# A change to a kernel

A Trainium2 kernel in raw Bass. Each change is traced through the code before it is run; then its result is given, and at the end why.

## The inputs

From the reference program:

~~~python
kernel_name = 'mk_seq_postln_d1_jaxref_r4_80e6c5'
~~~

The reference program's inputs, by name, type and shape:

~~~text
L0_attn_x: float32 [2, 2048, 256]
L0_attn_Wqkv: float32 [768, 256]
L0_attn_bqkv: float32 [768]
L0_attn_Wproj: float32 [256, 256]
L0_attn_bproj: float32 [256]
L0_attn_scale: float32 []
L0_ffn_w_fc: float32 [1024, 256]
L0_ffn_b_fc: float32 [1024]
L0_ffn_w_proj: float32 [256, 1024]
L0_ffn_b_proj: float32 [256]
~~~

## The kernel

This version passes the check below. Parts that the changes do not touch are left out, as marked.

~~~python
from contextlib import ExitStack
import concourse.bass as bass
from concourse import mybir
F32 = mybir.dt.float32
BF16 = mybir.dt.bfloat16
U32 = mybir.dt.uint32
ALU = mybir.AluOpType
ACT = mybir.ActivationFunctionType
AX_X = mybir.AxisListType.X
P = 128
HEADS = 16
LN_EPS = 1e-5
DEN_EPS = 1e-3
BLOCK_K = 32
MANTISSA = 3
EXPONENT_BITS = 0x7F800000
TINY = 2.0 ** -126
ROUNDER = 1.5 * 2.0 ** (23 - MANTISSA)
def wait(engine, sem, value):
    if isinstance(value, int) and value <= 0:
        return
    engine.wait_ge(sem, value)
def block_kernel(nc, x, Wqkv, bqkv, Wproj, bproj, scale, w_fc, b_fc, w_pr, b_pr, out):
    BATCH, T, C = x.shape
    HID = w_fc.shape[0]
    CC = C // P
    TILES = 4
    TOK = TILES * P
    ROUNDS = T // TOK
    CHUNKS = BATCH * ROUNDS
    E = 3 * C // P
    HC = HID // P
    HALF = HID // 2
    HD = C // HEADS
    HPC = P // HD
    XB = C // BLOCK_K
    HB = HID // BLOCK_K
    WARM_UP = 20
    assert BATCH == 2 and CC == 2 and E == 6 and HALF == 512 and TOK == 512
    x_d = x.rearrange("b (r t p) c -> b r p t c", t=TILES, p=P)
    out_d = out.rearrange("b (r t p) c -> b r p t c", t=TILES, p=P)
    with ExitStack() as ctx:
        def sb(name, shape, dt=F32):
            return ctx.enter_context(nc.sbuf_tensor(name, shape, dt))
        def bank(name):
            return ctx.enter_context(nc.psum_tensor(name, [P, 512], F32))
        def sem(name):
            return ctx.enter_context(nc.semaphore(name))
        ident = sb("ident", [P, P])
        ident16 = sb("ident16", [P, P], BF16)
# ... lines 51 to 70 left out
        b_pr_all = sb("b_pr_all", [P, C])
        x_sb = sb("x_sb", [P, 2, TILES, C])
        xT = sb("xT", [P, CC, TOK])
        expz = sb("expz", [P, 2, CC, TOK])
        qf = sb("qf", [P, CC, TOK])
        kf = sb("kf", [P, CC, TOK])
        kv = sb("kv", [P, CC, TOK])
        ksum = sb("ksum", [P, BATCH, CC, TOK])
        kvsum = sb("kvsum", [P, BATCH, CC, TOK])
        qk = sb("qk", [P, CC, TOK])
        num = sb("num", [P, CC, TOK])
        y = sb("y", [P, CC, TOK])
        ones_row = sb("ones_row", [P, TOK])
        den = sb("den", [P, TILES * HEADS])
        rec = sb("rec", [P, TILES, HEADS])
# ... lines 86 to 95 left out
        x_round = sb("x_round", [P, TILES * C])
        xq = sb("xq", [P, TILES, C], BF16)
        xqT = sb("xqT", [P, CC, TOK], BF16)
        h = sb("h", [P, TILES, HID])
        h_amax = sb("h_amax", [P, TILES, HB])
        h_round = sb("h_round", [P, 2, HID])
        hq = sb("hq", [P, TILES, HID], BF16)
        hT = sb("hT", [P, 2, HC, P], BF16)
        r2 = sb("r2", [P, TILES, C])
        w_fc_sb = h[:, 0:2].rearrange("p t n -> p (t n)").rearrange("p (e c) -> p e c", c=C)
        w_pr_sb = h[:, 2:4]
        w_round = h_round[:, :, :].rearrange("p t n -> p (t n)")
        w_q = [hq[:, 2 * n:2 * n + 2].rearrange("p t n -> p (t n)") for n in range(2)]
        stats2 = sb("stats2", [P, TILES, 6])
        mv2 = sb("mv2", [P, 4, TILES])
# ... lines 111 to 113 left out
        shift2 = sb("shift2", [P, TILES])
        o_sb = sb("o_sb", [P, TILES, C])
        abank = [bank(f"abank{i}") for i in range(2)]
        bbank = [bank(f"bbank{i}") for i in range(2)]
        hbank = [bank(f"hbank{i}") for i in range(2)]
        tbank = bank("tbank")
        dbank = bank("dbank")
        t16 = tbank[:, :].bitcast(BF16)
        down_ps = dbank[:, 0:C]
        den_ps = bbank[0][:, 0:TILES * HEADS]
        s_x = [sem(f"x_loaded{b}") for b in range(2)]
        s_wqk, s_wv, s_wproj, s_wfc, s_wpr = sem("wqk_loaded"), sem("wv_loaded"), sem("wproj_loaded"), sem("wfc_loaded"), sem("wpr_loaded")
        s_scale, s_bqkv, s_bias = sem("scale_loaded"), sem("bqkv_loaded"), sem("b_fc_loaded")
        s_brow_bc = sem("bproj_b_pr_loaded")
        s_out = sem("out_stored")
        s_ofree = sem("out_buffer_free")
        s_id = sem("ident_ready")
        s_half = sem("minus_half_ready")
        s_zb = sem("zbias_ready")
        s_wT_ps = sem("weights_transposed")
        s_wT = sem("weightsT_ready")
        s_w_amax, s_w_exp, s_w_magic, s_w_round, s_wq = sem("w_amax_done"), sem("w_exponent_done"), sem("w_rounder_ready"), sem("w_rounded"), sem("w_quantised")
        s_w16_ps, s_w16 = sem("wq_transposed"), sem("wqT_ready")
# ... lines 137 to 163 left out
        s_rs1 = sem("rstd1_ready")
        s_sh1 = sem("shift1_ready")
        s_x1 = sem("x1_ready")
        s_xamax, s_xexp, s_xmagic = sem("x_amax_done"), sem("x_exponent_done"), sem("x_rounder_ready")
        s_xround = sem("x_rounded")
        s_xq = sem("xq_ready")
        s_xqT_ps, s_xqT = sem("xqT_in_psum"), sem("xqT_ready")
        s_h_ps = sem("h_in_psum")
        s_h = sem("h_ready")
        s_hamax, s_hexp, s_hmagic = sem("h_amax_done"), sem("h_exponent_done"), sem("h_rounder_ready")
        s_hround = sem("h_rounded")
        s_hq = sem("hq_ready")
        s_hT_ps, s_hT = sem("hT_in_psum"), sem("hT_ready")
        s_down = sem("down_in_psum")
        s_r2 = sem("residual2_ready")
        s_st2 = sem("stats2_ready")
        s_mv2 = sem("mean_var2_ready")
        s_ve2 = sem("vareps2_ready")
        s_rs2 = sem("rstd2_ready")
# ... lines 183 to 186 left out
        def run(engine, step):
            with engine.Fori(0, ROUNDS - 1) as i:
                step((2 * i + 2, 0), (2 * i + 1, 1), (2 * i, 0))
                step((2 * i + 3, 1), (2 * i + 2, 0), (2 * i + 1, 1))
        @block.sync
        def _(sp):
            Wqkv_d = Wqkv.rearrange("(e p) c -> p e c", p=P)
            sp.dma_start(x_sb[:, 0], x_d[0, 0]).then_inc(s_x[0], 16)
            sp.dma_start(Wqkv_sb[:, 0:4], Wqkv_d[:, 0:4]).then_inc(s_wqk, 16)
            sp.dma_start(Wqkv_sb[:, 4:6], Wqkv_d[:, 4:6]).then_inc(s_wv, 16)
            sp.dma_start(w_fc_sb, w_fc.rearrange("(e p) c -> p e c", p=P)).then_inc(s_wfc, 16)
            sp.dma_start(w_pr_sb, w_pr.rearrange("(e p) c -> p e c", p=P)).then_inc(s_wpr, 16)
            sp.dma_start(x_sb[:, 1], x_d[1, 0]).then_inc(s_x[1], 16)
            def load(S, b, R):
                wait(sp, s_r1, 2 * S - 2)
                sp.dma_start(x_sb[:, b], x_d[b, bass.ds(R, 1)].rearrange("o p t c -> (o p) t c")).then_inc(s_x[b], 16)
            def store(S, b, R):
                wait(sp, s_o, S + 1)
                sp.dma_start(out_d[b, bass.ds(R, 1)].rearrange("o p t c -> (o p) t c"), o_sb[:, :, :]).then_inc(s_out, 16)
                wait(sp, s_out, 16 * S + 16)
                sp.sem_inc(s_ofree, 1)
            sp.wait_ge(s_bsplit, 5)
            for r in range(3):
                sp.dma_start(b_fc_rows[r:r + 1, :], b_part[:, r]).then_inc(s_brow, 16)
            sp.sem_inc(s_ofree, 1)
            load(2, 0, 1)
            with sp.Fori(0, ROUNDS - 2) as i:
                load(2 * i + 3, 1, i + 1)
                store(2 * i, 0, i)
                load(2 * i + 4, 0, i + 2)
                store(2 * i + 1, 1, i)
            load(CHUNKS - 1, 1, ROUNDS - 1)
            for n in range(CHUNKS - 4, CHUNKS - 1):
                store(n, n % 2, n // 2)
            for t in range(TILES):
                sp.wait_ge(s_o_last, t + 1)
                sp.dma_start(out_d[1, ROUNDS - 1, :, t], o_sb[:, t]).then_inc(s_out, 16)
            sp.wait_ge(s_out, 16 * (CHUNKS - 1 + TILES))
        @block.gpsimd
        def _(pool):
# ... lines 227 to 232 left out
            def feature_q(n, c):
                wait(pool, s_aq, 2 * n + c + 1)
                nc.gpsimd.tensor_tensor(qf[:, c], qf[:, c], expz[:, 0, c], ALU.add).then_inc(s_f[0], 1)
            def add_bproj(n, b):
                wait(pool, s_xT_ps, 2 * n + 2)
                if isinstance(n, int) and n == 0:
                    pool.wait_ge(s_brow_bc, 32)
                nc.gpsimd.tensor_tensor(x_sb[:, b], x_sb[:, b], bproj_all[:, :].unsqueeze(1).broadcast_to([P, TILES, C]),
                                        ALU.add).then_inc(s_xb, 1)
            def add_b_pr(n, b):
                nc.gpsimd.tensor_tensor(x1[:, b], x1[:, b], b_pr_all[:, :].unsqueeze(1).broadcast_to([P, TILES, C]),
                                        ALU.add).then_inc(s_x1b, 1)
            def q_times_ksum(n, b, c):
                wait(pool, s_f[0], 2 * n + c + 1)
                wait(pool, s_ksum, 2 * n + c + 1)
                nc.gpsimd.tensor_tensor(qk[:, c], qf[:, c], ksum[:, b, c], ALU.mult).then_inc(s_qk, 1)
            def q_times_kvsum(n, b, c):
                wait(pool, s_kvsum, 2 * n + c + 1)
                nc.gpsimd.tensor_tensor(num[:, c], qf[:, c], kvsum[:, b, c], ALU.mult).then_inc(s_num, 1)
            def scale_shift(S, vareps, rstd, negmean, shift, s_ve, s_rs, s_sh):
                wait(pool, s_ve, S + 1)
                nc.gpsimd.tensor_tensor(rstd[:, :], vareps[:, :], minus_half[:, :], ALU.pow).then_inc(s_rs, 1)
                wait(pool, s_rs, S + 1)
                nc.gpsimd.tensor_tensor(shift[:, :], negmean[:, :], rstd[:, :], ALU.mult).then_inc(s_sh, 1)
            def round_x(S, b):
                wait(pool, s_xmagic, S + 1)
                nc.gpsimd.tensor_tensor(x_round[:, :].rearrange("p (g j) -> p g j", j=BLOCK_K),
                                        x1[:, b].rearrange("p t (g j) -> p (t g) j", j=BLOCK_K),
                                        x_amax[:, :].unsqueeze(2).broadcast_to([P, TILES * XB, BLOCK_K]),
                                        ALU.add).then_inc(s_xround, 1)
            def round_h(S, t):
                wait(pool, s_hmagic, 4 * S + t + 1)
                if t >= 2:
                    wait(pool, s_hq, 4 * S + t - 1)
                nc.gpsimd.tensor_tensor(h_round[:, t % 2].rearrange("p (g j) -> p g j", j=BLOCK_K),
                                        h[:, t].rearrange("p (g j) -> p g j", j=BLOCK_K),
                                        h_amax[:, t].unsqueeze(2).broadcast_to([P, HB, BLOCK_K]),
                                        ALU.add).then_inc(s_hround, 1)
            def round_w(n):
                w = (w_fc_sb, w_pr_sb)[n].rearrange("p e (g j) -> p (e g) j", j=BLOCK_K)
                wait(pool, s_w_magic, n + 1)
                if n == 1:
                    pool.wait_ge(s_wq, 1)
                nc.gpsimd.tensor_tensor(w_round.rearrange("p (g j) -> p g j", j=BLOCK_K), w,
                                        w_amax[:, n].unsqueeze(2).broadcast_to([P, HC * XB, BLOCK_K]),
                                        ALU.add).then_inc(s_w_round, 1)
            def scale_shift_1(n):
                scale_shift(n, vareps1, rstd1, negmean1, shift1, s_ve1, s_rs1, s_sh1)
            def scale_shift_2(n):
                scale_shift(n, vareps2, rstd2, negmean2, shift2, s_ve2, s_rs2, s_sh2)
# ... lines 283 to 343 left out
        def _(act):
            act.dma_start(scale_sb[:, :], scale.rearrange("(o c) -> o c", o=1).broadcast_to([P, 1])).then_inc(s_scale, 16)
            with nc.allow_non_contiguous_dma(reason="768 biases, once"):
                act.dma_start(bqkv_sb[:, :], bqkv.rearrange("(e p) -> p e", p=P)).then_inc(s_bqkv, 16)
            act.dma_start(bproj_all[:, :], bproj.rearrange("(o c) -> o c", o=1).broadcast_to([P, C])).then_inc(s_brow_bc, 16)
            act.dma_start(b_pr_all[:, :], b_pr.rearrange("(o c) -> o c", o=1).broadcast_to([P, C])).then_inc(s_brow_bc, 16)
            act.dma_start(b_cols[:, :], b_fc.rearrange("(p j) -> p j", p=P)).then_inc(s_bias, 16)
            act.dma_start(Wproj_sb[:, :, :], Wproj.rearrange("(e p) c -> p e c", p=P)).then_inc(s_wproj, 16)
            def copy_wqkT(c, ps):
                act.wait_ge(s_scale, 16)
                act.wait_ge(s_wT_ps, c + 1)
                nc.scalar.activation(WqkvT[:, c, 0:2 * C], ps[:, :], ACT.Copy, scale=scale_sb[:, 0:1]).then_inc(s_wT, 1)
            def copy_wvT():
                act.wait_ge(s_wT_ps, 3)
                nc.scalar.copy(WqkvT[:, :, 2 * C:3 * C], bbank[0][:, :].rearrange("p (c n) -> p c n", c=CC)).then_inc(s_wT, 1)
            def copy_xT(n, c, ps):
                wait(act, s_xT_ps, 2 * n + c + 1)
                nc.scalar.copy(xT[:, c], ps[:, :]).then_inc(s_xT, 1)
            def activate(n, a, c, ps):
                row = CC * a + c
                if isinstance(n, int) and n == 0:
                    act.wait_ge(s_zb, 3)
                wait(act, s_qkv[a], 2 * n + c + 1)
                if a == 0:
                    wait(act, s_num, 2 * n + c - 1)
                    nc.scalar.activation(expz[:, a, c], ps[:, :], ACT.Relu, bias=zbias_neg[:, row:row + 1], scale=-1.0).then_inc(s_relu, 1)
                    nc.scalar.activation(qf[:, c], ps[:, :], ACT.Relu, bias=zbias[:, row:row + 1])
                    wait(act, s_relu, 2 * n + c + 1)
                    nc.scalar.activation(expz[:, a, c], expz[:, a, c], ACT.Exp, scale=-1.0).then_inc(s_z[a], 1)
                else:
                    nc.scalar.activation(expz[:, a, c], ps[:, :], ACT.Exp, bias=zbias[:, row:row + 1])
                    nc.scalar.activation(kf[:, c], ps[:, :], ACT.Identity, bias=zbias1[:, row:row + 1]).then_inc(s_z[a], 1)
            def gelu(n, t, half):
                wait(act, s_h_ps, 8 * n + 2 * t + half + 1)
                nc.scalar.activation(h[:, t, half * HALF:(half + 1) * HALF], hbank[half][:, :], ACT.Gelu).then_inc(s_h, 1)
            def copy_xqT(S):
                wait(act, s_xqT_ps, S + 1)
                nc.scalar.copy(xqT[:, :, :].rearrange("p c n -> p (c n)").bitcast(U32), tbank[:, :].bitcast(U32)).then_inc(s_xqT, 1)
            def copy_hT(S, t):
                wait(act, s_hT_ps, 4 * S + t + 1)
                if t >= 2:
                    wait(act, s_down, 4 * S + t - 1)
                nc.scalar.copy(hT[:, t % 2].rearrange("p c n -> p (c n)").bitcast(U32), tbank[:, :].bitcast(U32)).then_inc(s_hT, 1)
            def widen_rec(S):
                wait(act, s_rec, S + 1)
                nc.scalar.copy(rec_wide[:, :, :].rearrange("p t (h d) -> p (t h) d", d=HD),
                               rec[:, :, :].rearrange("p t h -> p (t h)").unsqueeze(2).broadcast_to([P, TILES * HEADS, HD])).then_inc(s_recw, 1)
            def normalise(dst, r, rstd, shift, s_done):
                for t in range(TILES):
                    last = nc.scalar.activation(dst[:, t], r[:, t], ACT.Identity, bias=shift[:, t:t + 1], scale=rstd[:, t:t + 1])
                last.then_inc(s_done, 1)
            def norm_2_last(n):
                wait(act, s_sh2, n + 1)
                wait(act, s_ofree, n + 1)
                for t in range(TILES):
                    nc.scalar.activation(o_sb[:, t], r2[:, t], ACT.Identity, bias=shift2[:, t:t + 1],
                                         scale=rstd2[:, t:t + 1]).then_inc(s_o_last, 1)
            def norm_1(S, b):
                wait(act, s_sh1, S + 1)
                normalise(x1[:, b], r1, rstd1, shift1, s_x1)
            def norm_2(S):
                wait(act, s_sh2, S + 1)
                wait(act, s_ofree, S + 1)
                normalise(o_sb, r2, rstd2, shift2, s_o)
            def copy_wprojT():
                act.wait_ge(s_wT_ps, 4)
                nc.scalar.copy(WprojT[:, :, :], tbank[:, :].rearrange("p (c n) -> p c n", c=CC)).then_inc(s_wT, 1)
            def copy_w_fcT(half):
                act.wait_ge(s_w16_ps, half + 1)
                nc.scalar.copy(w_fcT[:, half].bitcast(U32), hbank[half][:, :].bitcast(U32)).then_inc(s_w16, 1)
            def copy_w_prT(half):
                act.wait_ge(s_w16_ps, half + 3)
                nc.scalar.copy(w_prT[:, half * 4:half * 4 + 4].rearrange("p c n -> p (c n)").bitcast(U32),
                               hbank[half][:, :].bitcast(U32)).then_inc(s_w16, 1)
            copy_wqkT(0, abank[0])
            copy_wqkT(1, abank[1])
# ... lines 420 to 432 left out
            activate(1, 1, 0, abank[0])
            activate(1, 0, 0, abank[0])
            norm_1(0, 0)
            copy_w_prT(0)
            activate(1, 1, 1, abank[1])
            activate(1, 0, 1, abank[0])
            copy_xqT(0)
            copy_w_prT(1)
            gelu(0, 0, 0)
            gelu(0, 0, 1)
            widen_rec(1)
            gelu(0, 1, 0)
            gelu(0, 1, 1)
            def step(A, B, C):
# ... lines 447 to 450 left out
                n, b = C
                gelu(n, 2, 1)
                n, b = A
                copy_xT(n, 1, abank[1])
                n, b = C
                gelu(n, 3, 0)
                copy_hT(n, 0)
                gelu(n, 3, 1)
                n, b = A
                activate(n, 1, 0, abank[0])
                n, b = C
                copy_hT(n, 1)
                n, b = A
                activate(n, 0, 0, abank[1])
                n, b = B
                norm_1(n, b)
                n, b = A
                activate(n, 1, 1, abank[1])
                n, b = C
                copy_hT(n, 2)
                n, b = A
                activate(n, 0, 1, abank[0])
                n, b = C
                copy_hT(n, 3)
                n, b = B
                copy_xqT(n)
                gelu(n, 0, 0)
                gelu(n, 0, 1)
                n, b = A
                widen_rec(n)
                n, b = B
                gelu(n, 1, 0)
                gelu(n, 1, 1)
                n, b = C
                norm_2(n)
            run(act, step)
            gelu(6, 2, 0)
            gelu(6, 2, 1)
            copy_hT(6, 0)
            norm_1(7, 1)
            copy_hT(6, 1)
            gelu(6, 3, 0)
            gelu(6, 3, 1)
            copy_xqT(7)
            gelu(7, 0, 0)
            gelu(7, 0, 1)
            gelu(7, 1, 0)
            gelu(7, 1, 1)
            copy_hT(6, 2)
            gelu(7, 2, 0)
            gelu(7, 2, 1)
            copy_hT(6, 3)
            gelu(7, 3, 0)
            gelu(7, 3, 1)
            copy_hT(7, 0)
            norm_2(6)
            copy_hT(7, 1)
            copy_hT(7, 2)
            copy_hT(7, 3)
            norm_2_last(7)
        @block.vector
        def _(dve):
            nc.vector.memset(ones_row[:, :], 1.0)
            nc.vector.memset(ksum[:, :, :, TOK - 1:TOK], 0.0)
            nc.vector.memset(kvsum[:, :, :, TOK - 1:TOK], 0.0)
            nc.vector.memset(ones3[:, :], 1.0).then_inc(s_masks, 1)
            dve.wait_ge(s_id, 2)
            nc.vector.tensor_copy(ident16[:, :], ident[:, :]).then_inc(s_masks, 1)
            nc.vector.reduce_sum(headmask[:, :], ident[:, :].rearrange("p (h d) -> p h d", d=HD), AX_X).then_inc(s_masks, 1)
            dve.wait_ge(s_scale, 16)
# ... lines 521 to 525 left out
            def split_biases():
                dve.wait_ge(s_bias, 16)
                src = b_cols
                for r in range(3):
                    nc.vector.tensor_copy(b_part[:, r], src[:, :]).then_inc(s_bsplit, 1)
                    if r < 2:
                        dve.wait_ge(s_bsplit, 2 * r + 1)
                        nc.vector.tensor_tensor(b_rest[:, :], src[:, :], b_part[:, r], ALU.subtract).then_inc(s_bsplit, 1)
                        dve.wait_ge(s_bsplit, 2 * r + 2)
                    src = b_rest
            def rounder(amax, s_amax, s_exp, s_magic, n):
                wait(dve, s_amax, n)
                nc.vector.tensor_scalar(amax.bitcast(U32), amax.bitcast(U32), EXPONENT_BITS, None,
                                        ALU.bitwise_and).then_inc(s_exp, 1)
                wait(dve, s_exp, n)
                nc.vector.tensor_scalar(amax, amax, TINY, ROUNDER, ALU.max, ALU.mult).then_inc(s_magic, 1)
            def w_exponents(n):
                w, w_sem = ((w_fc_sb, s_wfc), (w_pr_sb, s_wpr))[n]
                w = w.rearrange("p e (g j) -> p (e g) j", j=BLOCK_K)
                dve.wait_ge(w_sem, 16)
                nc.vector.tensor_reduce(w_amax[:, n], w, AX_X, ALU.max, apply_absolute_value=True).then_inc(s_w_amax, 1)
                rounder(w_amax[:, n], s_w_amax, s_w_exp, s_w_magic, n + 1)
            def quantise_w(n):
                dve.wait_ge(s_w_round, n + 1)
                nc.vector.tensor_tensor(w_q[n].rearrange("p (g j) -> p g j", j=BLOCK_K),
                                        w_round.rearrange("p (g j) -> p g j", j=BLOCK_K),
                                        w_amax[:, n].unsqueeze(2).broadcast_to([P, HC * XB, BLOCK_K]),
                                        ALU.subtract).then_inc(s_wq, 1)
            def feature_k(n, c):
                wait(dve, s_ak, 2 * n + c + 1)
                nc.vector.scalar_tensor_tensor(kf[:, c], expz[:, 1, c], 1.0, kf[:, c], ALU.min, ALU.max).then_inc(s_f[1], 1)
            def multiply_kv(n, c, ps):
                wait(dve, s_kvsum, 2 * n + c - 1)
                wait(dve, s_qkv[2], 2 * n + c + 1)
                wait(dve, s_f[1], 2 * n + c + 1)
                nc.vector.scalar_tensor_tensor(kv[:, c], ps[:, :], bqkv_sb[:, 4 + c:5 + c], kf[:, c], ALU.add, ALU.mult).then_inc(s_kv, 1)
            def sum_k(n, b, c):
                wait(dve, s_f[1], 2 * n + c + 1)
                nc.vector.tensor_tensor_scan(ksum[:, b, c], ones_row[:, :], kf[:, c], ksum[:, b, c, TOK - 1:TOK],
                                             ALU.mult, ALU.add).then_inc(s_ksum, 1)
            def sum_kv(n, b, c):
                wait(dve, s_kv, 2 * n + c + 1)
                nc.vector.tensor_tensor_scan(kvsum[:, b, c], ones_row[:, :], kv[:, c], kvsum[:, b, c, TOK - 1:TOK],
                                             ALU.mult, ALU.add).then_inc(s_kvsum, 1)
            def denominator(S):
                wait(dve, s_den_ps, S + 1)
                nc.vector.tensor_scalar(den[:, :], den_ps, DEN_EPS, None, ALU.max).then_inc(s_den, 1)
                wait(dve, s_den, S + 1)
                nc.vector.reciprocal(rec[:, :, :].rearrange("p t h -> p (t h)"), den[:, :]).then_inc(s_rec, 1)
            def attention_out(n, c):
                wait(dve, s_recb, 2 * n + c + 1)
                wait(dve, s_num, 2 * n + c + 1)
                nc.vector.tensor_tensor(y[:, c], num[:, c], bbank[1 - c][:, :], ALU.mult).then_inc(s_y, 1)
            def residual_1(n, b, g):
                wait(dve, s_xb, n + 1)
                wait(dve, s_proj, 2 * n + g + 1)
                nc.vector.tensor_tensor(r1[:, 2 * g:2 * g + 2].rearrange("p t c -> p (t c)"), bbank[1 - g][:, :],
                                        x_sb[:, b, 2 * g:2 * g + 2].rearrange("p t c -> p (t c)"), ALU.add).then_inc(s_r1, 1)
            def mean_var(S, r, stats, mv, negmean, vareps, s_r, n_r, s_st, s_mv, s_ve):
                wait(dve, s_r, n_r)
# ... lines 586 to 598 left out
            def x_exponents(S, b):
                wait(dve, s_x1, S + 1)
                nc.vector.tensor_reduce(x_amax[:, :], x1[:, b].rearrange("p t (g j) -> p (t g) j", j=BLOCK_K), AX_X,
                                        ALU.max, apply_absolute_value=True).then_inc(s_xamax, 1)
                rounder(x_amax[:, :], s_xamax, s_xexp, s_xmagic, S + 1)
            def quantise_x(S):
                wait(dve, s_xround, S + 1)
                nc.vector.tensor_tensor(xq[:, :, :].rearrange("p t (g j) -> p (t g) j", j=BLOCK_K),
                                        x_round[:, :].rearrange("p (g j) -> p g j", j=BLOCK_K),
                                        x_amax[:, :].unsqueeze(2).broadcast_to([P, TILES * XB, BLOCK_K]),
                                        ALU.subtract).then_inc(s_xq, 1)
            def h_exponents(S, t):
                wait(dve, s_h, 8 * S + 2 * t + 2)
                nc.vector.tensor_reduce(h_amax[:, t], h[:, t].rearrange("p (g j) -> p g j", j=BLOCK_K), AX_X,
                                        ALU.max, apply_absolute_value=True).then_inc(s_hamax, 1)
                rounder(h_amax[:, t], s_hamax, s_hexp, s_hmagic, 4 * S + t + 1)
            def quantise_h(S, t):
                wait(dve, s_hround, 4 * S + t + 1)
                nc.vector.tensor_tensor(hq[:, t].rearrange("p (g j) -> p g j", j=BLOCK_K),
                                        h_round[:, t % 2].rearrange("p (g j) -> p g j", j=BLOCK_K),
                                        h_amax[:, t].unsqueeze(2).broadcast_to([P, HB, BLOCK_K]),
                                        ALU.subtract).then_inc(s_hq, 1)
            def residual_2(S, b, t):
                if t == 0:
                    wait(dve, s_x1b, S + 1)
                if isinstance(S, int) and t == 0:
                    wait(dve, s_o, S)
                wait(dve, s_down, 4 * S + t + 1)
                nc.vector.tensor_tensor(r2[:, t], down_ps, x1[:, b, t], ALU.add).then_inc(s_r2, 1)
            def mean_var_1(n):
                mean_var(n, r1, stats1, mv1, negmean1, vareps1, s_r1, 2 * n + 2, s_st1, s_mv1, s_ve1)
            def mean_var_2(n):
                mean_var(n, r2, stats2, mv2, negmean2, vareps2, s_r2, 4 * n + 4, s_st2, s_mv2, s_ve2)
# ... lines 632 to 747 left out
        def _(pe):
            pe.wait_ge(s_id, 2)
            for _ in range(WARM_UP):
                nc.tensor.transpose(dbank[:, 0:P], ident[:, :], ident[:, :])
            def transpose_wqk(c, ps):
                pe.wait_ge(s_wqk, 16)
                for e in range(4):
                    last = nc.tensor.transpose(ps[:, e * P:(e + 1) * P], Wqkv_sb[:, e, c * P:(c + 1) * P], ident[:, :])
                last.then_inc(s_wT_ps, 1)
            def transpose_wv():
                pe.wait_ge(s_wv, 16)
                for c in range(CC):
                    for e in range(2):
                        last = nc.tensor.transpose(bbank[0][:, c * C + e * P:c * C + (e + 1) * P],
                                                   Wqkv_sb[:, 4 + e, c * P:(c + 1) * P], ident[:, :])
                last.then_inc(s_wT_ps, 1)
            def transpose_x(n, b, c, ps):
                wait(pe, s_x[b], 8 * (n - b) + 16)
                for t in range(TILES):
                    last = nc.tensor.transpose(ps[:, t * P:(t + 1) * P], x_sb[:, b, t, c * P:(c + 1) * P], ident[:, :])
                last.then_inc(s_xT_ps, 1)
            def project(n, a, c, ps):
                if isinstance(n, int) and n == 0:
                    pe.wait_ge(s_wT, 3)
                wait(pe, s_xT, 2 * n + 2)
                e = CC * a + c
                for k in range(CC):
                    last = nc.tensor.matmul(ps[:, :], WqkvT[:, k, e * P:(e + 1) * P], xT[:, k], start=(k == 0), stop=(k == CC - 1))
                last.then_inc(s_qkv[a], 1)
            def denominators(n):
                if isinstance(n, int) and n == 0:
                    pe.wait_ge(s_masks, 3)
                wait(pe, s_qk, 2 * n + 2)
                for t in range(TILES):
                    for c in range(CC):
                        at = t * HEADS + c * HPC
                        last = nc.tensor.matmul(den_ps[:, at:at + HPC], qk[:, c, t * P:(t + 1) * P], headmask[:, :],
                                                start=True, stop=True)
                last.then_inc(s_den_ps, 1)
            def transpose_rec(n, c):
                wait(pe, s_recw, n + 1)
                for t in range(TILES):
                    last = nc.tensor.transpose(bbank[1 - c][:, t * P:(t + 1) * P], rec_wide[:, t, c * P:(c + 1) * P], ident[:, :])
                last.then_inc(s_recb, 1)
            def project_out(n, g):
                if isinstance(n, int) and n == 0:
                    pe.wait_ge(s_wT, 4)
                wait(pe, s_y, 2 * n + 2)
                for t in (2 * g, 2 * g + 1):
                    dst = bbank[1 - g][:, (t % 2) * C:(t % 2 + 1) * C]
                    for c in range(CC):
                        last = nc.tensor.matmul(dst, y[:, c, t * P:(t + 1) * P], WprojT[:, c], start=(c == 0), stop=(c == CC - 1))
                last.then_inc(s_proj, 1)
            def transpose_xq(n):
                wait(pe, s_xq, n + 1)
                for c in range(CC):
                    for t in range(TILES):
                        last = nc.tensor.transpose(t16[:, c * TOK + t * P:c * TOK + (t + 1) * P], xq[:, t, c * P:(c + 1) * P], ident16[:, :])
                last.then_inc(s_xqT_ps, 1)
            def up(n, t, half):
                if isinstance(n, int) and n == 0:
                    pe.wait_ge(s_w16, 4)
                    pe.wait_ge(s_brow, 3 * 16)
                wait(pe, s_xqT, n + 1)
                cols = slice(half * HALF, (half + 1) * HALF)
                nc.tensor.matmul(hbank[half][:, :], ones3[:, :], b_fc_rows[:, cols], start=True, stop=False)
                for c in range(CC):
                    last = nc.tensor.matmul(hbank[half][:, :], xqT[:, c, t * P:(t + 1) * P], w_fcT[:, c, cols],
                                            start=False, stop=(c == CC - 1))
                last.then_inc(s_h_ps, 1)
            def transpose_hq(n, t):
                wait(pe, s_hq, 4 * n + t + 1)
                for c in range(HC):
                    last = nc.tensor.transpose(t16[:, c * P:(c + 1) * P], hq[:, t, c * P:(c + 1) * P], ident16[:, :])
                last.then_inc(s_hT_ps, 1)
            def down(n, t):
                wait(pe, s_hT, 4 * n + t + 1)
                for c in range(HC):
                    last = nc.tensor.matmul(down_ps, hT[:, t % 2, c], w_prT[:, c], start=(c == 0), stop=(c == HC - 1))
                last.then_inc(s_down, 1)
            def transpose_wproj():
                pe.wait_ge(s_wproj, 16)
                for c in range(CC):
                    for e in range(CC):
                        last = nc.tensor.transpose(tbank[:, c * C + e * P:c * C + (e + 1) * P], Wproj_sb[:, e, c * P:(c + 1) * P], ident[:, :])
                last.then_inc(s_wT_ps, 1)
            def transpose_w_fc(c):
                pe.wait_ge(s_masks, 3)
                pe.wait_ge(s_wq, 1)
                ps = hbank[c][:, :].bitcast(BF16)
                for e in range(HC):
                    last = nc.tensor.transpose(ps[:, e * P:(e + 1) * P], w_q[0][:, e * C + c * P:e * C + (c + 1) * P], ident16[:, :])
                last.then_inc(s_w16_ps, 1)
            def transpose_w_pr(half):
                pe.wait_ge(s_wq, 2)
                ps = hbank[half][:, :].bitcast(BF16)
                for n in range(4):
                    for e in range(CC):
                        hc = half * 4 + n
                        last = nc.tensor.transpose(ps[:, n * C + e * P:n * C + (e + 1) * P], w_q[1][:, e * HID + hc * P:e * HID + (hc + 1) * P], ident16[:, :])
                last.then_inc(s_w16_ps, 1)
            transpose_wqk(0, abank[0])
            transpose_wqk(1, abank[1])
            transpose_wv()
            pe.wait_ge(s_wT, 1)
            transpose_x(0, 0, 0, abank[0])
            pe.wait_ge(s_wT, 2)
            transpose_x(0, 0, 1, abank[1])
            pe.wait_ge(s_xT, 1)
# ... lines 857 to 873 left out
            transpose_x(1, 1, 1, abank[1])
            pe.wait_ge(s_wT, 3)
            denominators(0)
            pe.wait_ge(s_xT, 3)
# ... lines 878 to 891 left out
            pe.wait_ge(s_aq, 3)
            project(1, 0, 1, abank[0])
            pe.wait_ge(s_w16, 1)
            transpose_w_pr(0)
            pe.wait_ge(s_ak, 4)
            project(1, 2, 1, abank[1])
            pe.wait_ge(s_wT, 4)
            transpose_xq(0)
            pe.wait_ge(s_w16, 2)
            transpose_w_pr(1)
            pe.wait_ge(s_w16, 3)
            up(0, 0, 0)
            pe.wait_ge(s_w16, 4)
            def step(A, B, C):
# ... lines 906 to 933 left out
                project_out(n, 0)
                n, b = C
                wait(pe, s_h, 8 * n + 5)
                up(n, 3, 0)
                wait(pe, s_h, 8 * n + 6)
                up(n, 3, 1)
                wait(pe, s_xqT, n + 1)
                transpose_hq(n, 0)
                n, b = A
                wait(pe, s_xT, 2 * n + 1)
                project(n, 1, 0, abank[0])
                n, b = B
                wait(pe, s_y, 2 * n + 2)
                project_out(n, 1)
                n, b = A
                wait(pe, s_xT, 2 * n + 2)
                project(n, 0, 0, abank[1])
                n, b = C
                down(n, 0)
                wait(pe, s_hT, 4 * n + 1)
                transpose_hq(n, 1)
                n, b = A
                wait(pe, s_ak, 2 * n + 1)
                project(n, 2, 0, abank[0])
                n, b = C
                wait(pe, s_r2, 4 * n + 1)
                down(n, 1)
                n, b = A
                wait(pe, s_aq, 2 * n + 1)
                project(n, 1, 1, abank[1])
                n, b = C
                wait(pe, s_hT, 4 * n + 2)
                transpose_hq(n, 2)
                n, b = A
                wait(pe, s_kv, 2 * n + 1)
                project(n, 0, 1, abank[0])
                wait(pe, s_ak, 2 * n + 2)
                project(n, 2, 1, abank[1])
                n, b = C
                wait(pe, s_hT, 4 * n + 3)
                transpose_hq(n, 3)
                wait(pe, s_r2, 4 * n + 2)
                down(n, 2)
                n, b = B
                wait(pe, s_hT, 4 * n)
                transpose_xq(n)
                n, b = C
                wait(pe, s_r2, 4 * n + 3)
                down(n, 3)
                n, b = B
                wait(pe, s_h, 8 * n - 1)
                up(n, 0, 0)
# ... lines 986 to 999 left out
            pe.wait_ge(s_y, 16)
            project_out(7, 1)
            pe.wait_ge(s_h, 51)
            up(6, 2, 0)
            pe.wait_ge(s_h, 52)
            up(6, 2, 1)
            pe.wait_ge(s_xqT, 7)
            transpose_hq(6, 0)
            pe.wait_ge(s_hT, 25)
            transpose_hq(6, 1)
            pe.wait_ge(s_r2, 24)
            down(6, 0)
            pe.wait_ge(s_h, 53)
            up(6, 3, 0)
            pe.wait_ge(s_h, 54)
            up(6, 3, 1)
            pe.wait_ge(s_r2, 25)
            down(6, 1)
            pe.wait_ge(s_hT, 26)
            transpose_xq(7)
            pe.wait_ge(s_h, 55)
            up(7, 0, 0)
            pe.wait_ge(s_h, 56)
            up(7, 0, 1)
            pe.wait_ge(s_h, 57)
            up(7, 1, 0)
            pe.wait_ge(s_h, 58)
            up(7, 1, 1)
            pe.wait_ge(s_h, 59)
            up(7, 2, 0)
            pe.wait_ge(s_xqT, 8)
            transpose_hq(6, 2)
            pe.wait_ge(s_h, 60)
            up(7, 2, 1)
            pe.wait_ge(s_r2, 26)
            down(6, 2)
            pe.wait_ge(s_hT, 27)
            transpose_hq(6, 3)
            pe.wait_ge(s_r2, 27)
            down(6, 3)
            pe.wait_ge(s_h, 61)
            up(7, 3, 0)
            pe.wait_ge(s_h, 62)
            up(7, 3, 1)
            pe.wait_ge(s_hT, 28)
            transpose_hq(7, 0)
            pe.wait_ge(s_hT, 29)
            transpose_hq(7, 1)
            pe.wait_ge(s_r2, 28)
            down(7, 0)
            pe.wait_ge(s_hT, 30)
            transpose_hq(7, 2)
            pe.wait_ge(s_r2, 29)
            down(7, 1)
            pe.wait_ge(s_hT, 31)
            transpose_hq(7, 3)
            pe.wait_ge(s_r2, 30)
            down(7, 2)
            pe.wait_ge(s_r2, 31)
            down(7, 3)
_INS = ['L0_attn_x', 'L0_attn_Wqkv', 'L0_attn_bqkv', 'L0_attn_Wproj', 'L0_attn_bproj', 'L0_attn_scale',
        'L0_ffn_w_fc', 'L0_ffn_b_fc', 'L0_ffn_w_proj', 'L0_ffn_b_proj']
def kernel(**inputs):
    import numpy as _np
    import concourse.bacc as _bacc
    from concourse import mybir as _mybir
    from concourse.bass_utils import run_bass_kernel_spmd as _run
    nc = _bacc.Bacc("TRN2", target_bir_lowering=False, num_devices=1)
    arrays, args = {}, []
    for name in _INS:
# ... lines 1070 to 1073 left out
        args.append(nc.dram_tensor(f"in_{name}_dram", a.shape, _mybir.dt.from_np(a.dtype), kind="ExternalInput").ap())
    shape = inputs['L0_attn_x'].shape
    args.append(nc.dram_tensor("out_dram", shape, _mybir.dt.float32, kind="ExternalOutput").ap())
# ... lines 1077 to 1080 left out
~~~

## The check

Each version is built for the chip and then run in the instruction-level simulator with its race detector on. The run must end, and the outputs must be finite and agree with the reference within bounds. A version can fail by a data race, a semaphore race, a deadlock, NaN or inf, wrong values, a read of memory that it has not written, or a refusal by the build. The simulator fills memory that was never written with NaN and refuses most reads of bytes that still belong to an earlier tile.

## Change 1, to the kernel above

~~~diff
--- before.py
+++ after.py
@@ -118,7 +118,6 @@
         hbank = [bank(f"hbank{i}") for i in range(2)]
         tbank = bank("tbank")
         dbank = bank("dbank")
-        t16 = tbank[:, :].bitcast(BF16)
         down_ps = dbank[:, 0:C]
         den_ps = bbank[0][:, 0:TILES * HEADS]
         s_x = [sem(f"x_loaded{b}") for b in range(2)]
@@ -126,7 +125,6 @@
         s_scale, s_bqkv, s_bias = sem("scale_loaded"), sem("bqkv_loaded"), sem("b_fc_loaded")
         s_brow_bc = sem("bproj_b_pr_loaded")
         s_out = sem("out_stored")
-        s_ofree = sem("out_buffer_free")
         s_id = sem("ident_ready")
         s_half = sem("minus_half_ready")
         s_zb = sem("zbias_ready")
@@ -167,13 +165,13 @@
         s_xamax, s_xexp, s_xmagic = sem("x_amax_done"), sem("x_exponent_done"), sem("x_rounder_ready")
         s_xround = sem("x_rounded")
         s_xq = sem("xq_ready")
-        s_xqT_ps, s_xqT = sem("xqT_in_psum"), sem("xqT_ready")
+        s_xqT = sem("xqT_ready")
         s_h_ps = sem("h_in_psum")
         s_h = sem("h_ready")
         s_hamax, s_hexp, s_hmagic = sem("h_amax_done"), sem("h_exponent_done"), sem("h_rounder_ready")
         s_hround = sem("h_rounded")
         s_hq = sem("hq_ready")
-        s_hT_ps, s_hT = sem("hT_in_psum"), sem("hT_ready")
+        s_hT = sem("hT_ready")
         s_down = sem("down_in_psum")
         s_r2 = sem("residual2_ready")
         s_st2 = sem("stats2_ready")
@@ -197,27 +195,58 @@
             sp.dma_start(w_fc_sb, w_fc.rearrange("(e p) c -> p e c", p=P)).then_inc(s_wfc, 16)
             sp.dma_start(w_pr_sb, w_pr.rearrange("(e p) c -> p e c", p=P)).then_inc(s_wpr, 16)
             sp.dma_start(x_sb[:, 1], x_d[1, 0]).then_inc(s_x[1], 16)
+            def transpose_hq(S, t):
+                wait(sp, s_hq, 4 * S + t + 1)
+                if t >= 2:
+                    wait(sp, s_down, 4 * S + t - 1)
+                sp.dma_start_transpose(hT[:, t % 2], hq[:, t]).then_inc(s_hT, 16)
+            def transpose_xq(S):
+                wait(sp, s_xq, S + 1)
+                wait(sp, s_h_ps, 8 * S)
+                for t in range(TILES):
+                    sp.dma_start_transpose(xqT[:, :, t * P:(t + 1) * P], xq[:, t]).then_inc(s_xqT, 16)
             def load(S, b, R):
                 wait(sp, s_r1, 2 * S - 2)
-                sp.dma_start(x_sb[:, b], x_d[b, bass.ds(R, 1)].rearrange("o p t c -> (o p) t c")).then_inc(s_x[b], 16)
+                sp.dma_start(x_sb[:, b], x_d[b, R]).then_inc(s_x[b], 16)
             def store(S, b, R):
                 wait(sp, s_o, S + 1)
-                sp.dma_start(out_d[b, bass.ds(R, 1)].rearrange("o p t c -> (o p) t c"), o_sb[:, :, :]).then_inc(s_out, 16)
-                wait(sp, s_out, 16 * S + 16)
-                sp.sem_inc(s_ofree, 1)
+                sp.dma_start(out_d[b, R], o_sb[:, :, :]).then_inc(s_out, 16)
             sp.wait_ge(s_bsplit, 5)
             for r in range(3):
                 sp.dma_start(b_fc_rows[r:r + 1, :], b_part[:, r]).then_inc(s_brow, 16)
-            sp.sem_inc(s_ofree, 1)
             load(2, 0, 1)
-            with sp.Fori(0, ROUNDS - 2) as i:
-                load(2 * i + 3, 1, i + 1)
-                store(2 * i, 0, i)
-                load(2 * i + 4, 0, i + 2)
-                store(2 * i + 1, 1, i)
-            load(CHUNKS - 1, 1, ROUNDS - 1)
-            for n in range(CHUNKS - 4, CHUNKS - 1):
-                store(n, n % 2, n // 2)
+            transpose_xq(0)
+            transpose_hq(0, 0)
+            transpose_hq(0, 1)
+            load(3, 1, 1)
+            transpose_hq(0, 2)
+            transpose_hq(0, 3)
+            transpose_xq(1)
+            for n in range(1, 5):
+                transpose_hq(n, 0)
+                store(n - 1, (n - 1) % 2, (n - 1) // 2)
+                transpose_hq(n, 1)
+                if n + 3 < CHUNKS:
+                    load(n + 3, (n + 3) % 2, (n + 3) // 2)
+                transpose_hq(n, 2)
+                transpose_hq(n, 3)
+                transpose_xq(n + 1)
+            transpose_hq(5, 0)
+            store(4, 0, 2)
+            for t in (1, 2, 3):
+                transpose_hq(5, t)
+            transpose_xq(6)
+            transpose_hq(6, 0)
+            store(5, 1, 2)
+            transpose_hq(6, 1)
+            transpose_xq(7)
+            transpose_hq(6, 2)
+            transpose_hq(6, 3)
+            transpose_hq(7, 0)
+            transpose_hq(7, 1)
+            store(6, 0, 3)
+            transpose_hq(7, 2)
+            transpose_hq(7, 3)
             for t in range(TILES):
                 sp.wait_ge(s_o_last, t + 1)
                 sp.dma_start(out_d[1, ROUNDS - 1, :, t], o_sb[:, t]).then_inc(s_out, 16)
@@ -376,14 +405,6 @@
             def gelu(n, t, half):
                 wait(act, s_h_ps, 8 * n + 2 * t + half + 1)
                 nc.scalar.activation(h[:, t, half * HALF:(half + 1) * HALF], hbank[half][:, :], ACT.Gelu).then_inc(s_h, 1)
-            def copy_xqT(S):
-                wait(act, s_xqT_ps, S + 1)
-                nc.scalar.copy(xqT[:, :, :].rearrange("p c n -> p (c n)").bitcast(U32), tbank[:, :].bitcast(U32)).then_inc(s_xqT, 1)
-            def copy_hT(S, t):
-                wait(act, s_hT_ps, 4 * S + t + 1)
-                if t >= 2:
-                    wait(act, s_down, 4 * S + t - 1)
-                nc.scalar.copy(hT[:, t % 2].rearrange("p c n -> p (c n)").bitcast(U32), tbank[:, :].bitcast(U32)).then_inc(s_hT, 1)
             def widen_rec(S):
                 wait(act, s_rec, S + 1)
                 nc.scalar.copy(rec_wide[:, :, :].rearrange("p t (h d) -> p (t h) d", d=HD),
@@ -394,7 +415,7 @@
                 last.then_inc(s_done, 1)
             def norm_2_last(n):
                 wait(act, s_sh2, n + 1)
-                wait(act, s_ofree, n + 1)
+                wait(act, s_out, 16 * n)
                 for t in range(TILES):
                     nc.scalar.activation(o_sb[:, t], r2[:, t], ACT.Identity, bias=shift2[:, t:t + 1],
                                          scale=rstd2[:, t:t + 1]).then_inc(s_o_last, 1)
@@ -403,7 +424,7 @@
                 normalise(x1[:, b], r1, rstd1, shift1, s_x1)
             def norm_2(S):
                 wait(act, s_sh2, S + 1)
-                wait(act, s_ofree, S + 1)
+                wait(act, s_out, 16 * S)
                 normalise(o_sb, r2, rstd2, shift2, s_o)
             def copy_wprojT():
                 act.wait_ge(s_wT_ps, 4)
@@ -436,7 +457,6 @@
             copy_w_prT(0)
             activate(1, 1, 1, abank[1])
             activate(1, 0, 1, abank[0])
-            copy_xqT(0)
             copy_w_prT(1)
             gelu(0, 0, 0)
             gelu(0, 0, 1)
@@ -454,26 +474,18 @@
                 copy_xT(n, 1, abank[1])
                 n, b = C
                 gelu(n, 3, 0)
-                copy_hT(n, 0)
                 gelu(n, 3, 1)
                 n, b = A
                 activate(n, 1, 0, abank[0])
-                n, b = C
-                copy_hT(n, 1)
                 n, b = A
                 activate(n, 0, 0, abank[1])
                 n, b = B
                 norm_1(n, b)
                 n, b = A
                 activate(n, 1, 1, abank[1])
-                n, b = C
-                copy_hT(n, 2)
                 n, b = A
                 activate(n, 0, 1, abank[0])
-                n, b = C
-                copy_hT(n, 3)
-                n, b = B
-                copy_xqT(n)
+                n, b = B
                 gelu(n, 0, 0)
                 gelu(n, 0, 1)
                 n, b = A
@@ -486,27 +498,18 @@
             run(act, step)
             gelu(6, 2, 0)
             gelu(6, 2, 1)
-            copy_hT(6, 0)
             norm_1(7, 1)
-            copy_hT(6, 1)
             gelu(6, 3, 0)
             gelu(6, 3, 1)
-            copy_xqT(7)
             gelu(7, 0, 0)
             gelu(7, 0, 1)
             gelu(7, 1, 0)
             gelu(7, 1, 1)
-            copy_hT(6, 2)
             gelu(7, 2, 0)
             gelu(7, 2, 1)
-            copy_hT(6, 3)
             gelu(7, 3, 0)
             gelu(7, 3, 1)
-            copy_hT(7, 0)
             norm_2(6)
-            copy_hT(7, 1)
-            copy_hT(7, 2)
-            copy_hT(7, 3)
             norm_2_last(7)
         @block.vector
         def _(dve):
@@ -798,30 +801,19 @@
                     for c in range(CC):
                         last = nc.tensor.matmul(dst, y[:, c, t * P:(t + 1) * P], WprojT[:, c], start=(c == 0), stop=(c == CC - 1))
                 last.then_inc(s_proj, 1)
-            def transpose_xq(n):
-                wait(pe, s_xq, n + 1)
-                for c in range(CC):
-                    for t in range(TILES):
-                        last = nc.tensor.transpose(t16[:, c * TOK + t * P:c * TOK + (t + 1) * P], xq[:, t, c * P:(c + 1) * P], ident16[:, :])
-                last.then_inc(s_xqT_ps, 1)
             def up(n, t, half):
                 if isinstance(n, int) and n == 0:
                     pe.wait_ge(s_w16, 4)
                     pe.wait_ge(s_brow, 3 * 16)
-                wait(pe, s_xqT, n + 1)
+                wait(pe, s_xqT, 64 * n + 64)
                 cols = slice(half * HALF, (half + 1) * HALF)
                 nc.tensor.matmul(hbank[half][:, :], ones3[:, :], b_fc_rows[:, cols], start=True, stop=False)
                 for c in range(CC):
                     last = nc.tensor.matmul(hbank[half][:, :], xqT[:, c, t * P:(t + 1) * P], w_fcT[:, c, cols],
                                             start=False, stop=(c == CC - 1))
                 last.then_inc(s_h_ps, 1)
-            def transpose_hq(n, t):
-                wait(pe, s_hq, 4 * n + t + 1)
-                for c in range(HC):
-                    last = nc.tensor.transpose(t16[:, c * P:(c + 1) * P], hq[:, t, c * P:(c + 1) * P], ident16[:, :])
-                last.then_inc(s_hT_ps, 1)
             def down(n, t):
-                wait(pe, s_hT, 4 * n + t + 1)
+                wait(pe, s_hT, 64 * n + 16 * t + 16)
                 for c in range(HC):
                     last = nc.tensor.matmul(down_ps, hT[:, t % 2, c], w_prT[:, c], start=(c == 0), stop=(c == HC - 1))
                 last.then_inc(s_down, 1)
@@ -895,8 +887,6 @@
             transpose_w_pr(0)
             pe.wait_ge(s_ak, 4)
             project(1, 2, 1, abank[1])
-            pe.wait_ge(s_wT, 4)
-            transpose_xq(0)
             pe.wait_ge(s_w16, 2)
             transpose_w_pr(1)
             pe.wait_ge(s_w16, 3)
@@ -937,8 +927,6 @@
                 up(n, 3, 0)
                 wait(pe, s_h, 8 * n + 6)
                 up(n, 3, 1)
-                wait(pe, s_xqT, n + 1)
-                transpose_hq(n, 0)
                 n, b = A
                 wait(pe, s_xT, 2 * n + 1)
                 project(n, 1, 0, abank[0])
@@ -950,8 +938,6 @@
                 project(n, 0, 0, abank[1])
                 n, b = C
                 down(n, 0)
-                wait(pe, s_hT, 4 * n + 1)
-                transpose_hq(n, 1)
                 n, b = A
                 wait(pe, s_ak, 2 * n + 1)
                 project(n, 2, 0, abank[0])
@@ -961,22 +947,14 @@
                 n, b = A
                 wait(pe, s_aq, 2 * n + 1)
                 project(n, 1, 1, abank[1])
-                n, b = C
-                wait(pe, s_hT, 4 * n + 2)
-                transpose_hq(n, 2)
                 n, b = A
                 wait(pe, s_kv, 2 * n + 1)
                 project(n, 0, 1, abank[0])
                 wait(pe, s_ak, 2 * n + 2)
                 project(n, 2, 1, abank[1])
                 n, b = C
-                wait(pe, s_hT, 4 * n + 3)
-                transpose_hq(n, 3)
                 wait(pe, s_r2, 4 * n + 2)
                 down(n, 2)
-                n, b = B
-                wait(pe, s_hT, 4 * n)
-                transpose_xq(n)
                 n, b = C
                 wait(pe, s_r2, 4 * n + 3)
                 down(n, 3)
@@ -1003,10 +981,6 @@
             up(6, 2, 0)
             pe.wait_ge(s_h, 52)
             up(6, 2, 1)
-            pe.wait_ge(s_xqT, 7)
-            transpose_hq(6, 0)
-            pe.wait_ge(s_hT, 25)
-            transpose_hq(6, 1)
             pe.wait_ge(s_r2, 24)
             down(6, 0)
             pe.wait_ge(s_h, 53)
@@ -1015,8 +989,6 @@
             up(6, 3, 1)
             pe.wait_ge(s_r2, 25)
             down(6, 1)
-            pe.wait_ge(s_hT, 26)
-            transpose_xq(7)
             pe.wait_ge(s_h, 55)
             up(7, 0, 0)
             pe.wait_ge(s_h, 56)
@@ -1027,32 +999,20 @@
             up(7, 1, 1)
             pe.wait_ge(s_h, 59)
             up(7, 2, 0)
-            pe.wait_ge(s_xqT, 8)
-            transpose_hq(6, 2)
             pe.wait_ge(s_h, 60)
             up(7, 2, 1)
             pe.wait_ge(s_r2, 26)
             down(6, 2)
-            pe.wait_ge(s_hT, 27)
-            transpose_hq(6, 3)
             pe.wait_ge(s_r2, 27)
             down(6, 3)
             pe.wait_ge(s_h, 61)
             up(7, 3, 0)
             pe.wait_ge(s_h, 62)
             up(7, 3, 1)
-            pe.wait_ge(s_hT, 28)
-            transpose_hq(7, 0)
-            pe.wait_ge(s_hT, 29)
-            transpose_hq(7, 1)
             pe.wait_ge(s_r2, 28)
             down(7, 0)
-            pe.wait_ge(s_hT, 30)
-            transpose_hq(7, 2)
             pe.wait_ge(s_r2, 29)
             down(7, 1)
-            pe.wait_ge(s_hT, 31)
-            transpose_hq(7, 3)
             pe.wait_ge(s_r2, 30)
             down(7, 2)
             pe.wait_ge(s_r2, 31)
~~~

### Trace

1. Hunks in order.
 - `t16`, `s_ofree`, `s_xqT_ps` and `s_hT_ps` go. `s_xqT` and `s_hT` stay, now counted in DMA units.
 - SP gains `transpose_hq` (reads `hq[:, t]`, writes `hT[:, t % 2]`, `s_hT` +16) and `transpose_xq` (four DMAs from `xq` into `xqT`, `s_xqT` +16 each). Its load/store loop is unrolled.
 - `store` loses its `s_out` wait and the `s_ofree` increment.
 - ACT loses `copy_xqT` and `copy_hT` with their waits. `norm_2` and `norm_2_last` wait on `s_out` at 16*S.
 - PE loses both transposes and their waits. `up` waits `s_xqT` at 64n+64, `down` waits `s_hT` at 64n+16t+16.
 - The DVE and Pool streams are not edited.

2. Removed names. Is `t16` still read? Its users were the two PE transposes, both removed. `tbank` is still used for Wproj, and `ident16` for the weight transposes. `s_ofree` was used at SP and in two ACT norms, all replaced. No printed line keeps a removed name.

3. Legality of the new DMAs. `hq[:, t]` is BF16 [128, 1024], and `hT[:, t % 2]` is BF16 [128, 8, 128]. `xq[:, t]` is [128, 256], and its destination `xqT[:, :, t*P:(t+1)*P]` is [128, 2, 128]. The Trainium skill's DMA page requires a transpose issued from SP or ACT, a 2-byte dtype, an SBUF destination, a partition count that is a multiple of 16 and 32-byte alignment. Every offset is a multiple of 256 bytes. All printed transposes sit on SP, so two transposing streams do not meet. The block layout (block c of 128 columns becomes `[:, c, :]`) is what `down` and `up` read, provided the builder lays blocks out so; the shapes admit that reading.

4. `s_xqT`. Four DMAs of one `transpose_xq` may be in flight together. `up(0, ...)` waits 64, which is the sum of all four. For n=1 `wait(sp, s_h_ps, 8 * S)` needs 8, so all `up(0)` matmuls, hence the 64 wait, are past before the next four are issued. For n=7 it is `s_h_ps` 56 and a wait of 512. Every target is the full total of what can have been issued, so no partial set can meet it. Closed.

5. `xq` reuse. Can `quantise_x(n+1)` overwrite `xq` while the DMA reads it? It needs `norm_1(n+1)` by way of `x_exponents`. On ACT, `norm_1` follows `gelu(n, 3, 1)`, which needs `up(n, 3, 1)` and so `s_xqT` 64n+64. For 7, however, the tail has `norm_1(7, 1)` before `gelu(6, 3, 0)`; it still follows `gelu(6, 2, 1)`, whose `up` waited 448. Closed.

6. `s_out`. Store S is issued after `s_o` S+1, and `norm_2(S)` is issued after `s_out` 16*S. So store S-1 is complete before store S exists. For S=1 the wait is 16, for S=7 it is 112. The last four stores only follow `norm_2_last`. Each wait is met by one set of increments. Closed.

7. Progress of SP. `load(3, 1, 1)` waits `s_r1` 4, reached after `project_out(1, 1)`, which stands ahead of `down(0, 0)` on PE. `transpose_hq(0, 2)` waits `s_down` 1 and `transpose_hq(0, 3)` waits 2, both before the matmuls that need them. `store(0)` waits `s_o` 1, given by `norm_2(0)` at the end of the first step, and needs nothing from a later SP entry. `transpose_xq(7)` needs `s_h_ps` 56, from `up(6, 3, 1)`, which PE reaches after `down(6, 0)`, already served by `transpose_hq(6, 0)`. `store(6)` needs `norm_2(6)`, after `gelu(7, 3, 1)`, whose `up` follows `down(6, 3)`. No cycle is seen in the printed lines.

8. `s_hT`, first trip. SP issues:
 `transpose_hq(0, 0)`: `s_hq` >= 1, then `s_hT` +16.
 `transpose_hq(0, 1)`: `s_hq` >= 2, then `s_hT` +16; the guard `if t >= 2` skips any `s_down` wait.
 PE's `down(0, 0)` waits `64 * 0 + 16 * 0 + 16` = 16. Does anything make the first DMA complete before the second is issued? `s_hq` 2 comes from `quantise_h(0, 1)` on DVE, which waits only `s_hround`; nothing there depends on `s_hT`. No SP wait on `s_hT` exists. So both DMAs may be in flight when PE waits for 16.
 The skill says a DMA's 16 is a count over engines that finish independently, and that two in-flight DMAs sharing one semaphore let the earlier wait pass before its data has landed. SP order is not completion order. The value 16 can be made of parts of both transposes, for example 10 + 6. `down(0, 0)` would then read `hT[:, 0]` partly unwritten.

9. Does it persist? `transpose_hq(0, 2)` needs `s_down` 1, but `transpose_hq(0, 1)` can still be in flight, so the wait of 32 in `down(0, 1)` can mix increments from (0, 1) and (0, 2). In the middle trip n=3, `down(3, 0)` waits 208, with `transpose_hq(3, 1)` separated from (3, 0) by `store(2)` only. That store waits `s_o` 3, which says nothing of `s_hT`. At n=7, (7, 0) and (7, 1) are adjacent, waits 464 and 480. Before the change `s_hT` was incremented by one in-order ACT stream, so the prefix counts were sound.

10. WAR on `hT`. `transpose_hq(n, 0)` has no `s_down` guard. In the loop it depends on `s_hq` 4n+1, hence `up(n, 0, ...)`, which PE issues after `down(n-1, 3)`; TensorE matmuls complete in order, so that closes. In the tail `up(7, 0, 0)` stands before `down(6, 2)`, so `transpose_hq(7, 0)` may overwrite `hT[:, 0]` before `down(6, 2)` read it. The preceding `transpose_hq(6, 3)` waits only `s_down` 26, while `down(6, 2)` gives 27. Only the left-out DVE order (`quantise_h(7, 0)` after `residual_2(6, 2)`) could close it. Open, and far later than step 8.

11. Likewise `hq[:, 2]` at chunk 7: `up(7, 2, 1)` precedes `down(6, 2)`, and the PE read `transpose_hq(6, 2)` that stood ahead of it is gone, so `quantise_h(7, 2)` is ordered after the DMA read of (6, 2) only through that same unseen DVE order. Open.

12. Weighing. The earliest fault in program order is the `s_hT` wait of 16 in `down(0, 0)`, which increments of two unordered DMAs can meet; it follows from printed lines alone and repeats in every chunk. The tail hazards on `hT` and `hq` are only possible and would come later. The forecast is a semaphore race. The residual chance of a pass lies in the detector treating DMAs of one queue as completing in order.

Verdict before the run: it fails with a semaphore race (chance of passing: 17 in 100).

### Result

The version failed with a semaphore race.

~~~text
SemaphoreRace: SP (I-72) increments semaphore 171:hT_ready from 16 to 32 and is not ordered after PE (I-1676)'s wait for it >= 16, which can be met by SP (I-70) (incremented it to 16) and also by this update: on hardware the wait may pass after either.
~~~

## Trying a fix

Step 8: SP I-70 and I-72 are `transpose_hq(0, 0)` and `transpose_hq(0, 1)`, PE I-1676 the wait of 16. SP must await earlier `s_hT` totals, keeping absolute targets. Step 10's guard and the order `copy_hT(6, 2)` gave `gelu(7, 2, 0)` are also restored.

~~~diff
--- before.py
+++ after.py
@@ -198,6 +198,6 @@
             def transpose_hq(S, t):
                 wait(sp, s_hq, 4 * S + t + 1)
-                if t >= 2:
-                    wait(sp, s_down, 4 * S + t - 1)
+                wait(sp, s_hT, 64 * S + 16 * t)
+                wait(sp, s_down, 4 * S + t - 1)
                 sp.dma_start_transpose(hT[:, t % 2], hq[:, t]).then_inc(s_hT, 16)
             def transpose_xq(S):
@@ -506,4 +506,5 @@
             gelu(7, 1, 0)
             gelu(7, 1, 1)
+            act.wait_ge(s_hT, 432)
             gelu(7, 2, 0)
             gelu(7, 2, 1)
~~~

Each `s_hT` increment now follows every increment that an earlier target counts, so no target mixes two transposes. `s_down` 27 and 28 protect `hT` in the tail; 432 orders the reuse of `h[:, 2]` and `hq[:, 2]` after `transpose_hq(6, 2)`. All these producers precede the new waits, so a deadlock is unlikely. The remaining risk is the assumed block layout of the DMA transpose and orders in left-out lines that the removed copies supplied. Chance of passing: 80 in 100.

The patched version passed the check.

The run confirms that these edits pass the check; it was not run on a chip. The wait on `s_hT` cures the reported fault, but adds more order than needed: SP waits for each `hq` transpose before issuing the next, so their overlap is given up. One semaphore per `hT` slot could keep it. The extended `s_down` guard and the wait for 432 address doubts on left-out orders; no run tested either alone. That guard is new for `t < 2`, not restored: `copy_hT` had none there, and the order came from PE, where `transpose_hq(7, 0)` stood after `down(6, 2)`.

## Why change 1 failed

The Trainium skill's DMA page gives the rule: up to 16 engines post their increments independently, and two DMAs in flight on one semaphore can fill an earlier wait early. Before the change ACT's in-order copies counted `s_hT` by 1. On a chip `down(0, 0)` could read part of `hT[:, 0]` before it lands; not run.

The trace in hindsight. Step 8 decided it, and the message confirms its counts.

Step 9 is incomplete in "separated from (3, 0) by `store(2)` only": `transpose_hq(3, 1)` also waits `s_hq` 14. It is false in "says nothing of `s_hT`": `s_o` 3 and `s_hq` 14 both come after `down(2, 3)`, which waited for `s_hT` 192. No printed line makes either wait for the 208 of `transpose_hq(3, 0)`, so its conclusion stands. Its 208, 464 and 480 recount correctly.

Steps 10 and 11 left doubts on the left-out DVE order. Their "only" is too strong: `quantise_h` waits for `round_h`, so the left-out Pool order could close them too. The patched version closes both by printed waits: `s_down` 27 before `transpose_hq(7, 0)`, and `s_hT` 432 before `gelu(7, 2, 0)`. The failing run stopped at the first race, so it does not show whether either doubt was a fault. Step 7 covered only printed lines. Step 3 assumed the transpose's block layout; the pass supports it for the simulator.

To carry over. When in-order engine copies become DMAs, check each cumulative semaphore wait for a DMA that it does not count and that may already be in flight on that semaphore. Waiting for the earlier total before issuing the next DMA works, at the cost of their overlap. One semaphore per buffer slot also works where the slot's next DMA waits for the consumer. Check too which buffer reuses the removed copies had ordered.
